# A change to a kernel

A Trainium2 kernel in Tile for eight cores. Each change is traced through the code before it is run; then its result is given, and at the end why.

## The reference

~~~python
import numpy as np
import jax
import jax.numpy as jnp
def _softmax(x, axis=-1):
    return jax.nn.softmax(x, axis=axis)
def _gelu(x):
    return jax.nn.gelu(x, approximate=True)
def _silu(x):
    return jax.nn.silu(x)
def _sigmoid(x):
    return jax.nn.sigmoid(x)
def _layernorm(x, axis=-1, eps=1e-05):
    m = jnp.mean(x, axis=axis, keepdims=True)
    v = jnp.var(x, axis=axis, keepdims=True)
    return (x - m) / jnp.sqrt(v + eps)
def _scatter_add(tgt, idx, src, axis=0):
    return tgt.at[idx].add(src)
def _segment_sum(src, seg, n):
    return jax.ops.segment_sum(src, seg, n)
kernel_name = 'mk_recurrent_d1_jaxref_r8_c731ec'
def setup_float32(seed: int=0):
    np.random.seed(seed)
    _w = jnp.asarray
    def _L0_attn_setup():
        import jax, jax.numpy as jnp
        from jax import lax
        import numpy as np
        D = 128
        H = 16
        DK = D // 2 // H
        DV = D // H
        GATE_NORM = 16.0
        SCALE = DK ** (-0.5)
        EPS = 1e-05
        def _split_heads(x, dh):
            B, L, _ = x.shape
            return x.reshape(B, L, H, dh).transpose(0, 2, 1, 3)
        def _gla_scan(q, k, v, log_gate):
            B = q.shape[0]
            qt = jnp.moveaxis(q, 2, 0)
            kt = jnp.moveaxis(k, 2, 0)
            vt = jnp.moveaxis(v, 2, 0)
            gt = jnp.exp(jnp.moveaxis(log_gate, 2, 0))
            def step(state, inp):
                qq, kk, vv, gg = inp
                state = state * gg[..., None] + kk[..., :, None] * vv[..., None, :]
                out = jnp.einsum('bhd,bhde->bhe', qq, state)
                return (state, out)
            init = jnp.zeros((B, H, DK, DV), dtype=q.dtype)
            _, outs = lax.scan(step, init, (qt, kt, vt, gt))
            return jnp.moveaxis(outs, 0, 2)
        key = jax.random.key(0)
        ks = jax.random.split(key, 10)
        s = 0.02
        return {'inputs': jax.random.normal(ks[0], (4, 512, D), dtype=jnp.float32), 'Wq': jax.random.normal(ks[1], (D, D // 2), dtype=jnp.float32) * s, 'Wk': jax.random.normal(ks[2], (D, D // 2), dtype=jnp.float32) * s, 'Wg1': jax.random.normal(ks[3], (D, 16), dtype=jnp.float32) * s, 'Wg2': jax.random.normal(ks[4], (16, D // 2), dtype=jnp.float32) * s, 'Wv': jax.random.normal(ks[5], (D, D), dtype=jnp.float32) * s, 'Wg': jax.random.normal(ks[6], (D, D), dtype=jnp.float32) * s, 'bg': jax.random.normal(ks[7], (D,), dtype=jnp.float32) * s, 'Wo': jax.random.normal(ks[8], (D, D), dtype=jnp.float32) * s}
    _L0_attn_in = _L0_attn_setup()
    def _L0_ffn_setup():
        import jax, jax.numpy as jnp
        import numpy as np
        HIDDEN = 128
        NUM_EXPERTS = 8
        TOP_K = 2
        key = jax.random.key(0)
        k_x, k_r, k_w1, k_w2 = jax.random.split(key, 4)
        x = jax.random.normal(k_x, (4, 256, HIDDEN), dtype=jnp.float32)
        router_w = jax.random.normal(k_r, (NUM_EXPERTS, HIDDEN), dtype=jnp.float32) * HIDDEN ** (-0.5)
        w1 = jax.random.normal(k_w1, (NUM_EXPERTS, HIDDEN, 2 * HIDDEN), dtype=jnp.float32) * HIDDEN ** (-0.5)
        w2 = jax.random.normal(k_w2, (NUM_EXPERTS, 2 * HIDDEN, HIDDEN), dtype=jnp.float32) * (2 * HIDDEN) ** (-0.5)
        return {'x': x, 'router_w': router_w, 'w1': w1, 'w2': w2}
    _L0_ffn_in = _L0_ffn_setup()
    _d = {'L0_attn_inputs': _L0_attn_in['inputs'], 'L0_attn_Wq': _L0_attn_in['Wq'], 'L0_attn_Wk': _L0_attn_in['Wk'], 'L0_attn_Wg1': _L0_attn_in['Wg1'], 'L0_attn_Wg2': _L0_attn_in['Wg2'], 'L0_attn_Wv': _L0_attn_in['Wv'], 'L0_attn_Wg': _L0_attn_in['Wg'], 'L0_attn_bg': _L0_attn_in['bg'], 'L0_attn_Wo': _L0_attn_in['Wo'], 'L0_ffn_router_w': _L0_ffn_in['router_w'], 'L0_ffn_w1': _L0_ffn_in['w1'], 'L0_ffn_w2': _L0_ffn_in['w2']}
    _x0 = _d['L0_attn_inputs']
    _d['L0_attn_inputs'] = jax.random.normal(jax.random.fold_in(jax.random.key(0), 1), (32, 256, 128), dtype=_x0.dtype)
    del _x0
    return _d
def reference_float32(L0_attn_inputs, L0_attn_Wq, L0_attn_Wk, L0_attn_Wg1, L0_attn_Wg2, L0_attn_Wv, L0_attn_Wg, L0_attn_bg, L0_attn_Wo, L0_ffn_router_w, L0_ffn_w1, L0_ffn_w2):
    def _L0_attn_ref(inputs, Wq, Wk, Wg1, Wg2, Wv, Wg, bg, Wo):
        import jax, jax.numpy as jnp
        from jax import lax
        import numpy as np
        D = 128
        H = 16
        DK = D // 2 // H
        DV = D // H
        GATE_NORM = 16.0
        SCALE = DK ** (-0.5)
        EPS = 1e-05
        def _split_heads(x, dh):
            B, L, _ = x.shape
            return x.reshape(B, L, H, dh).transpose(0, 2, 1, 3)
        def _gla_scan(q, k, v, log_gate):
            B = q.shape[0]
            qt = jnp.moveaxis(q, 2, 0)
            kt = jnp.moveaxis(k, 2, 0)
            vt = jnp.moveaxis(v, 2, 0)
            gt = jnp.exp(jnp.moveaxis(log_gate, 2, 0))
            def step(state, inp):
                qq, kk, vv, gg = inp
                state = state * gg[..., None] + kk[..., :, None] * vv[..., None, :]
                out = jnp.einsum('bhd,bhde->bhe', qq, state)
                return (state, out)
            init = jnp.zeros((B, H, DK, DV), dtype=q.dtype)
            _, outs = lax.scan(step, init, (qt, kt, vt, gt))
            return jnp.moveaxis(outs, 0, 2)
        B, L, _ = inputs.shape
        q = _split_heads(inputs @ Wq, DK)
        k = _split_heads(inputs @ Wk * SCALE, DK)
        kg = _split_heads(inputs @ Wg1 @ Wg2, DK)
        v = _split_heads(inputs @ Wv, DV)
        gate = jax.nn.silu(inputs @ Wg + bg)
        log_gate = jax.nn.log_sigmoid(kg) / GATE_NORM
        o = _gla_scan(q, k, v, log_gate)
        mu = jnp.mean(o, axis=-1, keepdims=True)
        var = jnp.var(o, axis=-1, keepdims=True)
        o = (o - mu) * lax.rsqrt(var + EPS)
        o = o.transpose(0, 2, 1, 3).reshape(B, L, D)
        return gate * o @ Wo
    def _L0_ffn_ref(x, router_w, w1, w2):
        import jax, jax.numpy as jnp
        import numpy as np
        HIDDEN = 128
        NUM_EXPERTS = 8
        TOP_K = 2
        bsz, seq, hidden = x.shape
        tokens = x.reshape(-1, hidden)
        logits = tokens @ router_w.T
        topk_vals, topk_idx = jax.lax.top_k(logits, TOP_K)
        weights = jax.nn.softmax(topk_vals, axis=-1)
        h = jnp.einsum('td,edf->etf', tokens, w1)
        h = jax.nn.gelu(h, approximate=False)
        out_all = jnp.einsum('etf,efd->etd', h, w2)
        out_ted = jnp.transpose(out_all, (1, 0, 2))
        gathered = jnp.take_along_axis(out_ted, topk_idx[:, :, None], axis=1)
        output = jnp.sum(weights[:, :, None] * gathered, axis=1)
        return output.reshape(bsz, seq, hidden)
    x = L0_attn_inputs
    xn = _layernorm(x, axis=-1)
    s = _L0_attn_ref(xn, L0_attn_Wq, L0_attn_Wk, L0_attn_Wg1, L0_attn_Wg2, L0_attn_Wv, L0_attn_Wg, L0_attn_bg, L0_attn_Wo)
    g = _silu(_L0_ffn_ref(xn, L0_ffn_router_w, L0_ffn_w1, L0_ffn_w2))
    x = x + s * g
    return x
_drawn_inputs = setup_float32
def setup_float32(seed=0):
    import zlib
    import numpy as np
    out = dict(_drawn_inputs(seed))
    spreads = {}
    factors = {'L0_attn_Wq': 8.0,
     'L0_attn_Wk': 8.0,
     'L0_attn_Wg1': 8.0,
     'L0_attn_Wg2': 8.0,
     'L0_attn_Wv': 8.0,
     'L0_attn_Wg': 8.0,
     'L0_attn_bg': 8.0,
     'L0_attn_Wo': 8.0,
     'L0_ffn_router_w': 8.0,
     'L0_ffn_w1': 8.0,
     'L0_ffn_w2': 8.0}
    for name, (base, spread) in spreads.items():
        noise = np.random.default_rng([zlib.crc32(name.encode()), seed]).standard_normal(out[name].shape)
        drawn = base * np.exp(spread * noise) if base else spread * noise
        out[name] = jnp.asarray(drawn.astype(out[name].dtype))
    for name, factor in factors.items():
        out[name] = (out[name] * factor).astype(out[name].dtype)
    return out
def setup_inputs():
    return {k: jnp.asarray(v).astype(jnp.bfloat16) for k, v in setup_float32(0).items()}
def reference(**inputs):
    out = reference_float32(**{k: v.astype(jnp.float32) for k, v in inputs.items()})
    return jax.tree.map(lambda v: v.astype(jnp.bfloat16), out)
~~~

## The kernel

This version passes the check below.

~~~python
import numpy as np
import ml_dtypes
from concourse import mybir, bass
from concourse.libnrt import PhysicalAddress
from concourse.replica_groups import logical_to_physical_core_id, get_dma_mask_from_physical
BF = mybir.dt.bfloat16
F32 = mybir.dt.float32
U32 = mybir.dt.uint32
I32 = mybir.dt.int32
A = mybir.AluOpType
AF = mybir.ActivationFunctionType
X = mybir.AxisListType.X
NE = 8
LN_EPS = 1e-5
GN_EPS = 1e-5
def input_shard_spec():
    return {"L0_attn_inputs": (("core_a", "core_b", "hbm"), None, None)}
def _constants():
    ident = np.eye(128, dtype=np.float32)
    rep = np.zeros((4, 4, 4, 4, 4, 4, 8), np.float32)
    for k in range(4):
        for h in range(4):
            for c in range(4):
                rep[k, h, c, c, k, h, :] = 1.0
    rep = np.tile(rep.reshape(64, 512), (2, 1))
    sel = np.zeros((4, 4, 8, 4, 8), np.float32)
    for h in range(4):
        sel[:, h, :, h, :] = np.eye(8, dtype=np.float32) - 0.125
    ctr = np.eye(128, dtype=np.float32) - 1.0 / 128
    rep = np.stack([rep * (np.arange(128) // 64 == s)[:, None] for s in range(2)], 1).reshape(128, 1024)
    full = np.concatenate([rep, sel.reshape(128, 32), ctr], axis=1)
    return ident.astype(ml_dtypes.bfloat16), full.astype(ml_dtypes.bfloat16)
ORDER = """
ms0:POOL st0:DVE xTt0:PE xTt1:PE pk1:POOL st1:DVE xTc0:ACT rw1:PE ln0:ACT xTc1:ACT wg1:PE rw2:DVE nb0:DVE
wg2:DVE ln1:ACT rw3:PE wuB:PE xna0:POOL rw4:DVE nb1:DVE xnb0:DVE xnb1:ACT lg:PE pv:POOL xna1:DVE wg3:PE
xnTt0:PE r1:DVE wg4:DVE xnTt1:PE pq:POOL r2:DVE wuC:PE pv1:POOL xnTc1:ACT pk0:POOL pv0:POOL xnTc0:ACT r3:DVE
v1m:PE qk1m:PE r4:ACT v1c:DVE v0m:PE qk1c:ACT q0m:PE r5a:DVE v0c:DVE kg1:PE d1s:DMA r5b:POOL ab1:ACT kg0:PE
q0c:DVE pz:POOL kvm1:PE e11:ACT ms1:POOL ab0:DVE l11:ACT d0s:DMA r6:PE kvm0:PE e10:ACT r7:DVE gl1:DVE vc1:ACT
dwd:DMA l10:ACT kv01:DVE vc0:ACT coll:POOL dk1:DMA H06:PE gl0:DVE gh1:ACT dv1:DMA kv00:DVE gh0:ACT go1:POOL
H02:PE dk0:DMA tab1:ACT go0:POOL gm12:PE dv0:DMA dwb00:DMA gm01:PE dq1:DMA gm00:PE G06:ACT sc01:DVE dq0:DMA
dwb01:DMA H15:PE G02:ACT sc00:DVE dwb11:DMA gm13:PE dwb10:DMA G15:ACT H11:PE kv13:DVE kv12:POOL H14:PE G11:ACT
kv11:DVE sc13:DVE gm02:PE G14:ACT kv10:POOL H00:PE sc12:DVE gm10:PE G00:ACT kv03:POOL H04:PE kv02:DVE H03:PE
G04:ACT sc10:DVE W02:POOL gm03:PE G03:ACT H07:PE sc03:DVE Z0:PE G07:ACT H05:PE qs13:POOL sc02:DVE H10:PE
G05:ACT Z1:PE qs12:POOL qs03:DVE G10:ACT qs01:DVE gm11:PE W00:DVE H16:PE qs00:POOL th0:ACT qs10:DVE H01:PE
qs02:DVE G16:ACT gz0:DVE Y00:PE W04:POOL W07:DVE G01:ACT O0:PE sc11:DVE H12:PE sq0:ACT H17:PE G12:ACT W06:POOL
Y02:PE n00:DVE H13:PE G17:ACT qs11:DVE n10:DVE W03:DVE Y07:PE th1:ACT n20:DVE O1:PE W01:DVE oe0:ACT W17a:POOL
Y03:PE n40:DVE sq1:ACT W05:DVE Y04:PE G13:ACT n50:POOL n01:DVE W14a:POOL Y06:PE n60:DVE n11:DVE n80:DVE
tab2:ACT Y01:PE n21:DVE gr0:DVE W13:POOL Y05:PE n41:DVE og0:DVE W10:DVE ot0:PE ye0:ACT n51:DVE oc0:ACT W12:DVE
Y10:PE si0:ACT sp0:PE n61:DVE W11:POOL gz1:DVE Y12:PE se0:ACT W15a:DVE Y13:PE oe1:ACT sg0:DVE n81:DVE Y17a:PE
fin0:DVE Y14a:PE gr1:DVE Y15a:PE W15b:POOL Y11:PE og1:DVE W16a:DVE ot1:PE W17b:DVE send0:POOL oc1:ACT W14b:DVE
Y15b:PE Y16a:PE W16b:DVE sp1:PE si1a:ACT Y17b:PE sg1a:DVE Y14b:PE Y16b:PE fin1a:DVE si1b:ACT send1a:POOL
sg1b:DVE fin1b:DVE send1:POOL
""".split()
def kernel(tc, ins, outs):
    nc = tc.nc
    out = outs[0] if isinstance(outs, (list, tuple)) else outs
    w = {k.replace("L0_attn_", "").replace("L0_ffn_", "f_"): v for k, v in ins.items()}
    c_id, c_rest = _constants()
    idram = nc.inline_tensor(c_id, name="ident")
    cdram = nc.inline_tensor(c_rest, name="consts")
    PE, V, S_, G, D = nc.tensor, nc.vector, nc.scalar, nc.gpsimd, nc.sync
    ENG = {"DVE": V, "POOL": G}
    with (
        tc.sbuf_pool(name="sb", bufs=1) as sb,
        tc.sbuf_pool(name="wk", bufs=2) as wk,
        tc.psum_pool(name="ps", bufs=1) as ps,
        tc.tile_pool(name="dr", bufs=1, space=bass.MemoryType.DRAM) as dr,
        tc.manual_schedule(),
    ):
        P = {}
        def bank(key, dt=F32, shape=(128, 512), tag="m", bufs=3):
            P[key] = ps.tile(list(shape), dt, name=tag, tag=tag, bufs=bufs)
            return P[key]
        def T(name, shape, dt=BF):
            return sb.tile(list(shape), dt, name=name)
        tord = lambda ap: ap.rearrange("q (p j) -> q j p", j=4)
        nat = lambda ap: ap.rearrange("q (j p) -> q j p", j=4)
        vh = lambda t: t.rearrange("p j (v h) -> p j v h", v=8)
        b8 = lambda ap: ap.unsqueeze(2).to_broadcast([128, 8, 8])
        flat = lambda t: t.rearrange("p c t -> p (c t)")
        flat3 = lambda t: t.rearrange("d a b c -> d (a b c)")
        rows = lambda a: a.rearrange("(r c) t -> r (c t)", c=4)
        recv = [T(f"recv{i}", (128, 8, 512)) for i in range(2)]
        fin = [T(f"fin{i}", (128, 4, 128)) for i in range(2)]
        xt = T("xt", (128, 2, 4, 128))
        ident = T("ident", (128, 128))
        cst = T("cst", (128, 1184))
        rep = cst[:, 0:1024].rearrange("p (s c q) -> p s c q", s=2, c=4)
        sel = cst[:, 1024:1056]
        ctr = cst[:, 1056:1184]
        wkk = T("wkk", (128, 64))
        wv = T("wv", (128, 128))
        wq = T("wq", (128, 64))
        wg1 = T("wg1", (128, 16))
        wg2 = T("wg2", (16, 64))
        rw = T("rw", (8, 128))
        w1s = T("w1s", (128, NE, 256))
        w2s = T("w2s", (128, NE, 2, 128))
        wg = T("wg", (128, 128))
        bg = T("bg", (1, 128))
        wgp = T("wgp", (128, 128))
        bgp = T("bgp", (1, 128))
        wo = T("wo", (128, 128))
        ones = T("ones", (1, 128))
        warm = T("warm", (128, 512))
        wkr = T("wkr", (128, 2, 4, 4, 8))
        wvr = T("wvr", (128, 2, 4, 4, 8))
        wqkp = T("wqkp", (128, 2, 64))
        wvp = T("wvp", (128, 128))
        st = T("st", (128, 8, 6), F32)
        mv = T("mv", (128, 8, 2), F32)
        rstd = T("rstd", (128, 8), F32)
        nb = T("nb", (128, 8), F32)
        lnv = T("lnv", (128, 8), F32)
        xn = T("xn", (128, 2, 4, 128))
        xT = T("xT", (128, 2, 512))
        xnT = T("xnT", (128, 2, 512))
        rwT = T("rwT", (128, 8))
        rT = T("rT", (128, 2, 8))
        wg1T = T("wg1T", (16, 128))
        w12 = T("w12", (128, 64))
        ab = [T(f"ab{u}", (128, 256), F32) for u in range(2)]
        gl = [T(f"gl{u}", (128, 256), F32) for u in range(2)]
        gf = [T(f"gf{u}", (128, 256), F32) for u in range(2)]
        ghi = [T(f"ghi{u}", (128, 256)) for u in range(2)]
        glo = [T(f"glo{u}", (128, 256)) for u in range(2)]
        ls = T("ls", (128, 8, 8), F32)
        mx = T("mx", (128, 8, 8), F32)
        le = T("le", (128, 8, 8), F32)
        ge = T("ge", (128, 8, 8), F32)
        dd = T("dd", (128, 8), F32)
        wr = T("wr", (128, 2, 8, 4))
        wT = T("wT", (64, 128))
        wb = T("wb", (128, 2, 8, 512))
        vr = [T(f"vr{u}", (128, 4, 512)) for u in range(2)]
        kr = [T(f"kr{u}", (128, 4, 512)) for u in range(2)]
        qr = [T(f"qr{u}", (128, 4, 512)) for u in range(2)]
        qkv = T("qkv", (128, 4, 512))
        S = [T(f"S{u}", (128, 4, 512)) for u in range(2)]
        hb = {}
        sq = [T(f"sq{u}", (128, 4, 128), F32) for u in range(2)]
        sqa = T("sqa", (128, 4, 4, 16), F32)
        sqb = T("sqb", (128, 4, 2, 16), F32)
        th = [T(f"th{u}", (128, 4, 128)) for u in range(2)]
        gz = [T(f"gz{u}", (128, 4, 128)) for u in range(2)]
        gr = [T(f"gr{u}", (128, 4, 128)) for u in range(2)]
        og = [T(f"og{u}", (128, 4, 128)) for u in range(2)]
        ob = [T(f"ob{u}", (128, 4, 128)) for u in range(2)]
        se = T("se", (128, 4, 128))
        ogT = [T(f"ogT{u}", (128, 4, 128)) for u in range(2)]
        nv = [T(f"nv{u}", (128, 4, 16), F32) for u in range(2)]
        nr = [T(f"nr{u}", (128, 4, 16), F32) for u in range(2)]
        na = [T(f"na{u}", (128, 4, 16), F32) for u in range(2)]
        npp = [T(f"np{u}", (128, 4, 16), F32) for u in range(2)]
        nrb = [T(f"nrb{u}", (128, 4, 16)) for u in range(2)]
        ye = T("ye", (128, 4, 128), F32)
        g2 = [T(f"g2{u}", (128, 4, 128)) for u in range(2)]
        sg = [T(f"sg{u}", (128, 4, 128)) for u in range(2)]
        dq = [dr.tile([2, 128, 512], BF, name=f"dq{u}") for u in range(2)]
        wd = dr.tile([64, 128], BF, name="wd")
        xs = w["inputs"].rearrange("(u s) l d -> u (s l) d", u=2)
        for u in range(2):
            D.dma_start(out=xt[:, u], in_=xs[u].rearrange("(p j) d -> p j d", j=4))
        S_.dma_start(out=ident[:], in_=idram[:, :])
        S_.preload_act_table_set("natural_log_exp_and_others")
        G.dma_start(out=wv[:], in_=w["Wv"][:, :])
        G.dma_start(out=wkk[:], in_=w["Wk"][:, :])
        D.dma_start(out=rw[:], in_=w["f_router_w"][:, :])
        D.dma_start(out=wg1[:], in_=w["Wg1"][:, :])
        D.dma_start(out=wg2[:], in_=w["Wg2"][:, :])
        D.dma_start(out=cst[:], in_=cdram[:, :])
        D.dma_start(out=wq[:], in_=w["Wq"][:, :])
        D.dma_start(out=w1s[:], in_=w["f_w1"].rearrange("e d f -> d e f"))
        D.dma_start(out=wg[:], in_=w["Wg"][:, :])
        D.dma_start(out=bg[:], in_=w["bg"][:].unsqueeze(0))
        D.dma_start(out=wo[:], in_=w["Wo"].rearrange("(h v) d -> v h d", v=8))
        D.dma_start(out=w2s[:], in_=w["f_w2"].rearrange("e (p i) d -> p e i d", i=2))
        V.memset(ones[:], 1.0)
        V.memset(warm[:], 0.0)
        wp = [ps.tile([128, 2, 512], F32, name=f"wp{i}", tag="h", bufs=2) for i in range(1)]
        X_ = {}
        def warm_up(n):
            for _ in range(n):
                PE.matmul(wp[0][:, 0], warm[:, 0:128], warm[:], start=True, stop=True)
        warm_up(5)
        X_["wuB"] = lambda e: warm_up(2)
        X_["wuC"] = lambda e: warm_up(2)
        def step(*names):
            def deco(f):
                for n in names:
                    X_[n] = f
                return f
            return deco
        def transposes(key, src):
            tp = bank(key, BF, (128, 4, 128))
            for j in range(4):
                PE.transpose(tp[:, j], src[:, j], ident[:])
        def evac(e, dst, src, scale=1.0):
            if e == "ACT":
                S_.activation(dst, src, AF.Copy, scale=scale)
            elif scale == 1.0:
                V.tensor_copy(dst, src)
            else:
                V.tensor_scalar(dst, src, scale, None, A.mult)
        k4 = wkk[:].rearrange("d (h c k) -> d c k h", h=4, c=4)
        v4 = wv[:].rearrange("d (h c v) -> d c h v", h=4, c=4)
        for c in range(2):
            X_[f"pk{c}"] = lambda e, c=c: G.tensor_copy(wkr[:, c], k4[:, c].unsqueeze(3).to_broadcast([128, 4, 4, 8]))
            X_[f"pv{c}"] = lambda e, c=c: G.tensor_copy(wvr[:, c], v4[:, c].unsqueeze(1).to_broadcast([128, 4, 4, 8]))
        @step("pq")
        def _(e):
            for i, t in enumerate((wq, wkk)):
                G.tensor_copy(wqkp[:, i].rearrange("d (k s) -> d k s", k=4), t[:].rearrange("d (s k) -> d k s", k=4))
        @step("pz")
        def _(e):
            for d, s in ((wgp, wg), (bgp, bg)):
                G.tensor_copy(d[:].rearrange("p (v h) -> p v h", v=8), s[:].rearrange("p (h v) -> p v h", v=8))
        @step("pv")
        def _(e):
            for h in range(4):
                G.tensor_copy(wvp[:, h * 32:h * 32 + 32].rearrange("d (v c) -> d v c", c=4), wv[:, h * 32:h * 32 + 32].rearrange("d (c v) -> d v c", c=4))
        for u in range(2):
            X_[f"xTt{u}"] = lambda e, u=u: transposes(f"xT{u}", xt[:, u])
            X_[f"xTc{u}"] = lambda e, u=u: evac(e, xT[:, u].rearrange("p (j t) -> p j t", j=4), P[f"xT{u}"][:])
            X_[f"xnTt{u}"] = lambda e, u=u: transposes(f"xnT{u}", xn[:, u])
            X_[f"xnTc{u}"] = lambda e, u=u: evac(e, xnT[:, u].rearrange("p (j t) -> p j t", j=4), P[f"xnT{u}"][:])
            def f_st(e, u=u):
                for j in range(4):
                    V.bn_stats(st[:, u * 4 + j], xt[:, u, j])
                for j in range(4):
                    V.bn_aggr(mv[:, u * 4 + j], st[:, u * 4 + j])
            X_[f"st{u}"] = f_st
            def f_ln(e, u=u):
                s4 = slice(u * 4, u * 4 + 4)
                S_.activation(lnv[:, s4], mv[:, s4, 1], AF.Ln, bias=LN_EPS)
                S_.activation(rstd[:, s4], lnv[:, s4], AF.Exp, scale=-0.5)
            X_[f"ln{u}"] = f_ln
            def f_nb(e, u=u):
                s4 = slice(u * 4, u * 4 + 4)
                V.scalar_tensor_tensor(nb[:, s4], mv[:, s4, 0], -1.0, rstd[:, s4], A.mult, A.mult)
            X_[f"nb{u}"] = f_nb
            for h, js in (("a", (0, 1)), ("b", (2, 3))):
                def f_xn(e, u=u, js=js):
                    for j in js:
                        k = u * 4 + j
                        if e == "ACT":
                            S_.activation(xn[:, u, j], xt[:, u, j], AF.Identity, bias=nb[:, k:k + 1], scale=rstd[:, k:k + 1])
                        else:
                            ENG[e].tensor_scalar(xn[:, u, j], xt[:, u, j], rstd[:, k:k + 1], nb[:, k:k + 1], A.mult, A.add)
                X_[f"xn{h}{u}"] = f_xn
            def f_kg(e, u=u):
                kg = bank(f"kg{u}", F32, (128, 256))
                xsq = xnT[:, u].rearrange("d (j s p) -> d s j p", j=4, s=2)
                for s in range(2):
                    PE.matmul(kg[s * 64:(s + 1) * 64], w12[:], xsq[:, s], start=True, stop=True)
            X_[f"kg{u}"] = f_kg
            def f_ab(e, u=u):
                if e == "ACT":
                    S_.activation(ab[u][:], P[f"kg{u}"][:], AF.Abs)
                else:
                    V.tensor_scalar(ab[u][:].bitcast(U32), P[f"kg{u}"][:].bitcast(U32), 0x7FFFFFFF, None, A.bitwise_and)
            X_[f"ab{u}"] = f_ab
            X_[f"e1{u}"] = lambda e, u=u: S_.activation(ab[u][:], ab[u][:], AF.Exp, scale=-1.0)
            X_[f"l1{u}"] = lambda e, u=u: S_.activation(ab[u][:], ab[u][:], AF.Ln, bias=1.0)
            def f_gl(e, u=u):
                V.scalar_tensor_tensor(tord(gl[u][:]), nat(P[f"kg{u}"][:]), 0.0, nat(ab[u][:]), A.min, A.subtract)
                V.memset(gl[u][:, 0:1], -1e6)
            X_[f"gl{u}"] = f_gl
            def f_gh(e, u=u):
                S_.activation(ghi[u][:], gl[u][:], AF.Exp, scale=1.0 / 16)
                S_.activation(gf[u][:], gl[u][:], AF.Exp, scale=1.0 / 16)
            X_[f"gh{u}"] = f_gh
            X_[f"go{u}"] = lambda e, u=u: ENG[e].tensor_tensor(glo[u][:], gf[u][:], ghi[u][:], A.subtract)
        X_["rw1"] = lambda e: PE.transpose(bank("rw1", BF, (128, 8))[:], rw[:], ident[0:8, 0:8])
        X_["rw2"] = lambda e: V.tensor_copy(rwT[:], P["rw1"][:])
        X_["rw3"] = lambda e: PE.matmul(bank("rw3", F32, (128, 8))[:], ctr, rwT[:], start=True, stop=True)
        @step("rw4")
        def _(e):
            V.tensor_copy(rT[:, 0], P["rw3"][:])
            V.tensor_tensor(rT[:, 1], P["rw3"][:], rT[:, 0], A.subtract)
        X_["wg1"] = lambda e: PE.transpose(bank("wg1", BF, (16, 128))[:], wg1[:], ident[:])
        X_["wg2"] = lambda e: V.tensor_copy(wg1T[:], P["wg1"][:])
        X_["wg3"] = lambda e: PE.matmul(bank("wg3", F32, (128, 64))[:], wg1T[:], wg2[:], start=True, stop=True)
        X_["wg4"] = lambda e: V.tensor_copy(w12[:].rearrange("d (k s) -> d k s", k=4), P["wg3"][:].rearrange("d (s k) -> d k s", k=4))
        @step("lg")
        def _(e):
            lg = bank("lg", F32, (128, 8, 8), "y", 1)
            for u in range(2):
                for j in range(4):
                    for i in range(2):
                        PE.matmul(lg[:, u * 4 + j], xT[:, u, j * 128:(j + 1) * 128], rT[:, i], start=(u == 0 and j == 0 and i == 0), stop=(i == 1), skip_group_check=True)
        X_["r1"] = lambda e: V.tensor_tensor(ls[:], P["lg"][:], b8(rstd[:]), A.mult)
        @step("r2")
        def _(e):
            for k in range(8):
                V.max(mx[:, k], ls[:, k])
            V.tensor_tensor(ge[:], ls[:], b8(mx[:, :, 1]), A.is_ge)
        @step("r3")
        def _(e):
            ENG[e].tensor_tensor(dd[:], mx[:, :, 1], mx[:, :, 0], A.subtract)
            ENG[e].tensor_tensor(le[:], ls[:], b8(mx[:, :, 0]), A.subtract)
        @step("r4")
        def _(e):
            S_.activation(dd[:], dd[:], AF.Exp)
            S_.activation(le[:], le[:], AF.Exp)
        @step("r5a")
        def _(e):
            V.tensor_scalar(dd[:], dd[:], 1.0, None, A.add)
            V.reciprocal(dd[:], dd[:])
        @step("r5b")
        def _(e):
            ENG[e].tensor_tensor(ge[:], ge[:], le[:], A.mult)
            ENG[e].tensor_tensor(wr[:].rearrange("p u e j -> p u j e"), ge[:].rearrange("p (u j) e -> p u j e", u=2),
                                 b8(dd[:]).rearrange("p (u j) e -> p u j e", u=2), A.mult)
        X_["r6"] = lambda e: PE.transpose(bank("r6", BF, (64, 128))[:], wr[:].rearrange("p u e j -> p (u e j)"), ident[:])
        X_["r7"] = lambda e: V.tensor_copy(wT[:], P["r6"][:])
        X_["dwd"] = lambda e: D.dma_start(out=wd[:], in_=wT[:])
        for u in range(2):
            for i in range(2):
                X_[f"dwb{u}{i}"] = lambda e, u=u, i=i: D.dma_start(out=wb[:, u, i * 4:i * 4 + 4].rearrange("p e t -> p (e t)"),
                                                                  in_=wd[u * 32 + i * 16:u * 32 + i * 16 + 16].rearrange("r p -> (r p)").partition_broadcast(128))
        for c in range(4):
            def f_kvm(e, c=c):
                p = bank(f"kv{c}", F32, (128, 2, 512), "h", 2)
                PE.matmul(p[:, 1], flat3(wvr[:, c]), xnT[:, 0], start=True, stop=True)
                PE.matmul(p[:, 0], flat3(wkr[:, c]), xnT[:, 0], start=True, stop=True)
            X_[f"kvm{c}"] = f_kvm
            X_[f"vc{c}"] = lambda e, c=c: S_.activation(vr[0][:, c], P[f"kv{c}"][:, 1], AF.Copy, scale=0.5)
            X_[f"kv0{c}"] = lambda e, c=c: V.tensor_tensor(tord(kr[0][:, c]), nat(P[f"kv{c}"][:, 0]), nat(vr[0][:, c]), A.mult)
            for u in range(2):
                if u == 1 or c > 1:
                    X_[f"kv{u}{c}"] = lambda e, u=u, c=c: ENG[e].tensor_tensor(kr[u][:, c], kr[u][:, c], vr[u][:, c], A.mult)
        for u in range(2):
            cs = slice((2, 0)[u], 4)
            ts = slice(cs.start * 512, 2048)
            X_[f"q0m" if u == 0 else "qk1m"] = lambda e, u=u: PE.matmul(bank(f"qk{u}")[:], wqkp[:].rearrange("d i f -> d (i f)"), xnT[:, u], start=True, stop=True)
            X_[f"q0c" if u == 0 else "qk1c"] = lambda e, u=u: evac(e, tord(qkv[:, 2 * u]), nat(P[f"qk{u}"][:]))
            X_[f"v{u}m"] = lambda e, u=u: PE.matmul(bank(f"v{u}")[:], wvp[:], xnT[:, u], start=True, stop=True)
            X_[f"v{u}c"] = lambda e, u=u: evac(e, tord(qkv[:, 2 * u + 1]), nat(P[f"v{u}"][:]), 0.5)
            X_[f"d{u}s"] = lambda e, u=u: D.dma_start(out=dq[u][:].rearrange("i p t -> p i t"), in_=qkv[:, 2 * u:2 * u + 2])
            X_[f"dk{u}"] = lambda e, u=u, cs=cs, ts=ts: D.dma_start(out=flat(kr[u][:, cs]), in_=rows(dq[u][0, 64:128])[:, ts].unsqueeze(1).to_broadcast([16, 8, ts.stop - ts.start]))
            X_[f"dv{u}"] = lambda e, u=u, cs=cs, ts=ts: D.dma_start(out=flat(vr[u][:, cs]), in_=rows(dq[u][1])[:, ts].unsqueeze(0).to_broadcast([4, 32, ts.stop - ts.start]))
            X_[f"dq{u}"] = lambda e, u=u: D.dma_start(out=flat(qr[u][:]), in_=rows(dq[u][0, 0:64]).unsqueeze(1).to_broadcast([16, 8, 2048]))
        X_["tab1"] = lambda e: S_.preload_act_table_set("gelu_and_others")
        X_["tab2"] = lambda e: S_.preload_act_table_set("silu_and_others")
        for u in range(2):
            for c in range(4):
                def f_gm(e, u=u, c=c):
                    gp = bank(f"g{u}{c}")
                    for s in range(2):
                        for i, t in enumerate((ghi, glo)):
                            PE.matmul(gp[:, s * 256:(s + 1) * 256], rep[:, s, c], t[u][:], start=(s == 0 and i == 0), stop=(i == 1), skip_group_check=True)
                X_[f"gm{u}{c}"] = f_gm
                X_[f"sc{u}{c}"] = lambda e, u=u, c=c: V.tensor_tensor_scan(S[u][:, c], P[f"g{u}{c}"][:], kr[u][:, c], 0.0, A.mult, A.add)
                X_[f"qs{u}{c}"] = lambda e, u=u, c=c: ENG[e].tensor_tensor(S[u][:, c], S[u][:, c], qr[u][:, c], A.mult)
            for x in range(NE):
                def f_H(e, u=u, x=x):
                    hp = bank(f"h{u}{x}", F32, (128, 2, 512), "h", 2)
                    for i in range(2):
                        PE.matmul(hp[:, i], w1s[:, x, i::2], xnT[:, u], start=True, stop=True)
                X_[f"H{u}{x}"] = f_H
                def f_G(e, u=u, x=x):
                    hb[u, x] = T(f"hb{u}{x}", (128, 2, 512))
                    S_.activation(hb[u, x][:], P[f"h{u}{x}"][:], AF.Gelu)
                X_[f"G{u}{x}"] = f_G
                parts = {"": (0, 4)} if u == 0 or x < 4 else {"a": (0, 2), "b": (2, 4)}
                for h, (j0, j1) in parts.items():
                    t = slice(j0 * 128, j1 * 128)
                    X_[f"W{u}{x}{h}"] = lambda e, u=u, x=x, t=t: ENG[e].tensor_tensor(
                        hb[u, x][:, :, t], hb[u, x][:, :, t], wb[:, u, x, t].unsqueeze(1).to_broadcast([128, 2, t.stop - t.start]), A.mult)
                    def f_Y(e, u=u, x=x, js=range(j0, j1)):
                        if x == 0:
                            bank(f"y{u}", F32, (128, 4, 128), "y", 1)
                        for i in range(2):
                            for j in js:
                                PE.matmul(P[f"y{u}"][:, j], hb[u, x][:, i, j * 128:(j + 1) * 128], w2s[:, x, i], start=(x == 0 and i == 0 and j == 0), stop=(i == 1), skip_group_check=True)
                    X_[f"Y{u}{x}{h}"] = f_Y
            def f_O(e, u=u):
                op = bank(f"o{u}", F32, (128, 4, 128))
                for j in range(4):
                    for c in range(4):
                        PE.matmul(op[:, j].rearrange("p (v h c) -> p c h v", h=4, c=4)[:, c], S[u][:, c, j::4], sel, start=(j == 0 and c == 0), stop=True, skip_group_check=True)
            X_[f"O{u}"] = f_O
            X_[f"sq{u}"] = lambda e, u=u: S_.activation(sq[u][:], P[f"o{u}"][:], AF.Square)
            def f_Z(e, u=u):
                zp = bank(f"z{u}", F32, (128, 4, 128))
                PE.matmul(zp[:], ones[:], bgp[:].unsqueeze(1).to_broadcast([1, 4, 128]), start=True, stop=False, skip_group_check=True)
                for j in range(4):
                    PE.matmul(zp[:, j], xnT[:, u, j * 128:(j + 1) * 128], wgp[:], start=False, stop=True, skip_group_check=True)
            X_[f"Z{u}"] = f_Z
            X_[f"th{u}"] = lambda e, u=u: S_.activation(th[u][:], P[f"z{u}"][:], AF.Tanh, scale=0.5)
            X_[f"gz{u}"] = lambda e, u=u: V.scalar_tensor_tensor(gz[u][:], th[u][:], 1.0, P[f"z{u}"][:], A.add, A.mult)
            def f_n0(e, u=u):
                s = vh(sq[u])
                if e == "DVE":
                    V.tensor_reduce(nv[u][:], s.rearrange("p j v h -> p j h v"), X, A.add)
                else:
                    G.tensor_tensor(sqa[:], s[:, :, 0:4], s[:, :, 4:8], A.add)
                    G.tensor_tensor(sqb[:], sqa[:, :, 0:2], sqa[:, :, 2:4], A.add)
                    G.tensor_tensor(nv[u][:], sqb[:, :, 0], sqb[:, :, 1], A.add)
            X_[f"n0{u}"] = f_n0
            f = 8 ** 0.5 / 2
            I = lambda t: t[:].bitcast(I32)
            X_[f"n1{u}"] = lambda e, u=u: ENG[e].tensor_scalar(nv[u][:], nv[u][:], 8 * GN_EPS, None, A.add)
            X_[f"n2{u}"] = lambda e, u=u: V.tensor_scalar(I(nr[u]), I(nv[u]), -0.5, float(0x5F3759DF), A.mult, A.add)
            X_[f"n4{u}"] = lambda e, u=u: ENG[e].tensor_tensor(na[u][:], nr[u][:], nr[u][:], A.mult)
            X_[f"n5{u}"] = lambda e, u=u: ENG[e].tensor_tensor(na[u][:], na[u][:], nv[u][:], A.mult)
            X_[f"n6{u}"] = lambda e, u=u: V.scalar_tensor_tensor(npp[u][:], na[u][:], -10.0 / 3, na[u][:], A.add, A.mult)
            X_[f"n8{u}"] = lambda e, u=u: V.scalar_tensor_tensor(nrb[u][:], npp[u][:], 5.0, nr[u][:], A.add, A.mult)
            X_[f"gr{u}"] = lambda e, u=u: ENG[e].tensor_tensor(vh(gr[u]), vh(gz[u]), nrb[u][:].unsqueeze(2).to_broadcast([128, 4, 8, 16]), A.mult)
            X_[f"oe{u}"] = lambda e, u=u: S_.activation(ob[u][:], P[f"o{u}"][:], AF.Copy, scale=0.375 * f)
            X_[f"og{u}"] = lambda e, u=u: ENG[e].tensor_tensor(og[u][:], ob[u][:], gr[u][:], A.mult)
            X_[f"ot{u}"] = lambda e, u=u: transposes(f"ot{u}", og[u])
            X_[f"oc{u}"] = lambda e, u=u: evac(e, ogT[u][:], P[f"ot{u}"][:])
            def f_sp(e, u=u):
                sp = bank(f"sp{u}", F32, (128, 4, 128))
                for j in range(4):
                    PE.matmul(sp[:, j], ogT[u][:, j], wo[:], start=(j == 0), stop=True, skip_group_check=True)
            X_[f"sp{u}"] = f_sp
        X_["ye0"] = lambda e: S_.copy(ye[:], P["y0"][:])
        X_["si0"] = lambda e: S_.activation(g2[0][:], ye[:], AF.Silu)
        X_["se0"] = lambda e: S_.copy(se[:], P["sp0"][:])
        X_["sg0"] = lambda e: ENG[e].tensor_tensor(sg[0][:], se[:], g2[0][:], A.mult)
        X_["fin0"] = lambda e: ENG[e].tensor_tensor(fin[0][:], sg[0][:], xt[:, 0], A.add)
        for i, x in enumerate("ab"):
            js = slice(2 * i, 2 * i + 2)
            X_[f"si1{x}"] = lambda e, js=js: S_.activation(g2[1][:, js], P["y1"][:, js], AF.Silu)
            X_[f"sg1{x}"] = lambda e, js=js: V.tensor_tensor(sg[1][:, js], P["sp1"][:, js], g2[1][:, js], A.mult)
            X_[f"fin1{x}"] = lambda e, js=js: V.tensor_tensor(fin[1][:, js], sg[1][:, js], xt[:, 1, js], A.add)
        X_["ms0"] = lambda e: ENG[e].memset(recv[0][:].bitcast(U32), 0)
        X_["ms1"] = lambda e: ENG[e].memset(recv[1][:].bitcast(U32), 0)
        orr = out.rearrange("(r u s) l d -> u r (s l d)", r=8, u=2)
        cc = None
        def send(n, u, js):
            src = fin[u][:, js].rearrange("p j d -> p (j d)")
            cols = slice(js.start * 128, js.stop * 128)
            for arm in tc.SwitchCoreId([mybir.EngineType.Pool, mybir.EngineType.SP]):
                rank = arm.logical % 8
                root = arm.logical - rank
                dphys = logical_to_physical_core_id(root, arm.node_id_4)
                if rank == 0:
                    if n == 0:
                        cc.wait_entry_barrier(synchronizes=[r[:] for r in recv])
                    tot = 0
                    for s in range(1, 8):
                        sphys = logical_to_physical_core_id(root + s, arm.node_id_4)
                        tot += bin(get_dma_mask_from_physical(sphys, dphys)).count("1")
                    cc.wait_inc(cc.sems[n], tot, acquire=[recv[u][:, :, cols]])
                    D.dma_start(out=orr[u][0].rearrange("(p f) -> p f", p=128)[:, cols], in_=src)
                    D.dma_start(out=orr[u][1:8].rearrange("r (p f) -> p r f", p=128)[:, :, cols], in_=recv[u][:, 1:8, cols])
                else:
                    pa = PhysicalAddress.from_phys(dphys, node_id=arm.node_id_4)
                    cc.remote_dma(recv[u][:, rank, cols], src, remote_sem=cc.sems[n], pid=pa.pnc, routing_id=pa.rid,
                                  dma_engine_mask=get_dma_mask_from_physical(int(arm) % 128, dphys))
        X_["send0"] = lambda e: send(0, 0, slice(0, 4))
        X_["send1a"] = lambda e: send(1, 1, slice(0, 2))
        X_["send1"] = lambda e: send(2, 1, slice(2, 4))
        names = [s.split(":") for s in ORDER]
        cut = [n for n, _ in names].index("coll")
        for n, e in names[:cut]:
            X_[n](e)
        with tc.collective(replica_groups=[list(range(8))], shared_outs=[r[:] for r in recv], sems=3) as cc:
            for n, e in names[cut + 1:]:
                X_[n](e)
~~~

## The check

Each version is built for the chip and then run in the instruction-level simulator with its race detector on. The run must end, and the outputs must be finite and agree with the reference within bounds. A version can fail by a data race, a semaphore race, a deadlock, NaN or inf, wrong values, a read of memory that it has not written, or a refusal by the build. The simulator fills memory that was never written with NaN and refuses most reads of bytes that still belong to an earlier tile. Tile gives a tile its slot at its first write; tiles of one tag take their slots in the order in which the code first writes them, while other ready work may be reordered; a deadlock over slots is found when the kernel is built.

## Change 1, to the kernel above

~~~diff
--- before.py
+++ after.py
@@ -5,6 +5,7 @@
 from concourse.replica_groups import logical_to_physical_core_id, get_dma_mask_from_physical
 BF = mybir.dt.bfloat16
 F32 = mybir.dt.float32
+F16 = mybir.dt.float16
 U32 = mybir.dt.uint32
 I32 = mybir.dt.int32
 A = mybir.AluOpType
@@ -28,28 +29,29 @@
         sel[:, h, :, h, :] = np.eye(8, dtype=np.float32) - 0.125
     ctr = np.eye(128, dtype=np.float32) - 1.0 / 128
     rep = np.stack([rep * (np.arange(128) // 64 == s)[:, None] for s in range(2)], 1).reshape(128, 1024)
-    full = np.concatenate([rep, sel.reshape(128, 32), ctr], axis=1)
-    return ident.astype(ml_dtypes.bfloat16), full.astype(ml_dtypes.bfloat16)
+    rest = np.concatenate([sel.reshape(128, 32), ctr], axis=1).astype(ml_dtypes.bfloat16)
+    full = np.concatenate([rep.astype(np.float16).view(np.uint16), rest.view(np.uint16)], axis=1)
+    return ident.astype(ml_dtypes.bfloat16), full.view(ml_dtypes.bfloat16)
 ORDER = """
-ms0:POOL st0:DVE xTt0:PE xTt1:PE pk1:POOL st1:DVE xTc0:ACT rw1:PE ln0:ACT xTc1:ACT wg1:PE rw2:DVE nb0:DVE
-wg2:DVE ln1:ACT rw3:PE wuB:PE xna0:POOL rw4:DVE nb1:DVE xnb0:DVE xnb1:ACT lg:PE pv:POOL xna1:DVE wg3:PE
-xnTt0:PE r1:DVE wg4:DVE xnTt1:PE pq:POOL r2:DVE wuC:PE pv1:POOL xnTc1:ACT pk0:POOL pv0:POOL xnTc0:ACT r3:DVE
-v1m:PE qk1m:PE r4:ACT v1c:DVE v0m:PE qk1c:ACT q0m:PE r5a:DVE v0c:DVE kg1:PE d1s:DMA r5b:POOL ab1:ACT kg0:PE
-q0c:DVE pz:POOL kvm1:PE e11:ACT ms1:POOL ab0:DVE l11:ACT d0s:DMA r6:PE kvm0:PE e10:ACT r7:DVE gl1:DVE vc1:ACT
-dwd:DMA l10:ACT kv01:DVE vc0:ACT coll:POOL dk1:DMA H06:PE gl0:DVE gh1:ACT dv1:DMA kv00:DVE gh0:ACT go1:POOL
-H02:PE dk0:DMA tab1:ACT go0:POOL gm12:PE dv0:DMA dwb00:DMA gm01:PE dq1:DMA gm00:PE G06:ACT sc01:DVE dq0:DMA
-dwb01:DMA H15:PE G02:ACT sc00:DVE dwb11:DMA gm13:PE dwb10:DMA G15:ACT H11:PE kv13:DVE kv12:POOL H14:PE G11:ACT
-kv11:DVE sc13:DVE gm02:PE G14:ACT kv10:POOL H00:PE sc12:DVE gm10:PE G00:ACT kv03:POOL H04:PE kv02:DVE H03:PE
-G04:ACT sc10:DVE W02:POOL gm03:PE G03:ACT H07:PE sc03:DVE Z0:PE G07:ACT H05:PE qs13:POOL sc02:DVE H10:PE
-G05:ACT Z1:PE qs12:POOL qs03:DVE G10:ACT qs01:DVE gm11:PE W00:DVE H16:PE qs00:POOL th0:ACT qs10:DVE H01:PE
-qs02:DVE G16:ACT gz0:DVE Y00:PE W04:POOL W07:DVE G01:ACT O0:PE sc11:DVE H12:PE sq0:ACT H17:PE G12:ACT W06:POOL
-Y02:PE n00:DVE H13:PE G17:ACT qs11:DVE n10:DVE W03:DVE Y07:PE th1:ACT n20:DVE O1:PE W01:DVE oe0:ACT W17a:POOL
-Y03:PE n40:DVE sq1:ACT W05:DVE Y04:PE G13:ACT n50:POOL n01:DVE W14a:POOL Y06:PE n60:DVE n11:DVE n80:DVE
-tab2:ACT Y01:PE n21:DVE gr0:DVE W13:POOL Y05:PE n41:DVE og0:DVE W10:DVE ot0:PE ye0:ACT n51:DVE oc0:ACT W12:DVE
-Y10:PE si0:ACT sp0:PE n61:DVE W11:POOL gz1:DVE Y12:PE se0:ACT W15a:DVE Y13:PE oe1:ACT sg0:DVE n81:DVE Y17a:PE
-fin0:DVE Y14a:PE gr1:DVE Y15a:PE W15b:POOL Y11:PE og1:DVE W16a:DVE ot1:PE W17b:DVE send0:POOL oc1:ACT W14b:DVE
-Y15b:PE Y16a:PE W16b:DVE sp1:PE si1a:ACT Y17b:PE sg1a:DVE Y14b:PE Y16b:PE fin1a:DVE si1b:ACT send1a:POOL
-sg1b:DVE fin1b:DVE send1:POOL
+ms0:POOL st0:DVE xTt0:PE xTt1:PE pv0:POOL xTc0:DVE ln0:ACT pv:POOL rw1:PE xTc1:ACT nb0:DVE st1:DVE xna0:POOL
+wg1:PE xnb0:ACT wuB:PE pv1:POOL wg2:DVE pq:POOL rw2:DVE ln1:ACT xnTt0:PE pk1:POOL wg3:PE rw3:PE nb1:DVE
+xnTc0:ACT wuC:PE pk0:POOL wg4:DVE xna1:DVE pz:POOL kg0:PE rw4:DVE xnb1:POOL q0m:PE ab0:ACT v0m:PE q0c:DVE
+lg:PE e10:ACT v0c:ACT xnTt1:PE r1:DVE kvm1:PE l10:ACT r2:DVE d0s:DMA xnTc1:ACT vc1:ACT gl0:DVE v1m:PE r3:POOL
+kg1:PE v1c:ACT qk1m:PE ab1:DVE kvm0:PE gh0:ACT qk1c:DVE Z0:PE e11:ACT kv01:DVE go0:POOL d1s:DMA l11:ACT H07:PE
+dv0:DMA vc0:ACT ms1:POOL gl1:DVE gm00:PE r4:ACT dk0:DMA kv00:DVE gh1:ACT dq0:DMA H16:PE r5a:DVE sc00:DVE
+tab1:ACT r5b:POOL gm01:PE go1:POOL dk1:DMA r6:PE r7:DVE gm03:PE sc01:DVE G16:ACT dwd:DMA dv1:DMA H00:PE
+G07:ACT kv02:POOL kv03:DVE gm02:PE sc03:DVE G00:ACT H04:PE coll:POOL qs01:POOL qs00:DVE H12:PE G04:ACT
+sc02:DVE gm11:PE th0:ACT qs03:POOL H15:PE G12:ACT gz0:DVE dwb00:DMA gm13:PE qs02:DVE dq1:DMA H06:PE G15:ACT
+dwb01:DMA O0:PE dwb11:DMA G06:ACT kv13:DVE kv10:POOL H05:PE kv11:DVE dwb10:DMA sc13:DVE H01:PE sq0:ACT
+kv12:POOL G05:ACT gm10:PE sc11:DVE G01:ACT W00:POOL H11:PE n00:DVE gm12:PE G11:ACT sc10:DVE H17:PE H10:PE
+G17:ACT qs11:POOL Y00:PE sc12:DVE G10:ACT H02:PE qs13:POOL Z1:PE qs10:DVE G02:ACT qs12:DVE H03:PE W06:DVE
+n10:POOL W01:POOL O1:PE th1:ACT n20:DVE W07:DVE G03:ACT H14:PE n40:DVE W05:DVE Y06:PE sq1:ACT W02:DVE Y07:PE
+G14:ACT W04:POOL n50:DVE H13:PE W03:DVE Y01:PE G13:ACT n60:DVE n01:DVE Y05:PE n80:DVE gz1:DVE oe0:ACT Y03:PE
+n11:POOL W14a:POOL tab2:ACT gr0:DVE Y02:PE n21:DVE og0:DVE Y04:PE W10:DVE n41:POOL ot0:PE n51:POOL ye0:ACT
+W13:DVE W17a:POOL oc0:ACT Y10:PE n61:DVE W11:DVE si0:ACT sp0:PE n81:DVE Y14a:PE W12:DVE se0:ACT gr1:POOL
+Y11:PE oe1:ACT sg0:DVE Y13:PE fin0:DVE W15b:POOL Y12:PE og1:DVE W16a:DVE ot1:PE W15a:DVE send0:POOL Y17a:PE
+oc1:ACT W14b:DVE Y16a:PE W17b:DVE Y15a:PE W16b:DVE sp1:PE si1a:ACT Y17b:PE sg1a:DVE Y14b:PE Y16b:PE fin1a:DVE
+Y15b:PE send1a:POOL si1b:ACT sg1b:DVE fin1b:DVE send1:POOL
 """.split()
 def kernel(tc, ins, outs):
     nc = tc.nc
~~~

### Trace

1. Hunks in order.
 - `F16 = mybir.dt.float16` is a new module name.
 - `_constants()`: the first 1024 columns of `full` now hold `rep.astype(np.float16).view(np.uint16)`. The last 160 (`sel` 32, `ctr` 128) hold bf16 bits. The whole array is returned by `full.view(ml_dtypes.bfloat16)`, shape still (128, 1184).
 - `ORDER` is rewritten: other positions, some other engines (`xTc0:DVE`, `xnb1:POOL`, `v0c:ACT`, `r3:POOL`, `gr1:POOL`), and a later `coll`. It touches PSUM tags `m` (3), `h` (2), `y` (1) and the `hb` tiles.
 - No hunk touches the kernel body.

2. `F16`: does any line use it? The printed body declares `cst = T("cst", (128, 1184))`, whose default is `dt=BF`, and `rep = cst[:, 0:1024].rearrange("p (s c q) -> p s c q", s=2, c=4)` with no `bitcast`. `ghi` and `glo` are `T(f"ghi{u}", (128, 256))`, also BF. The name is unused.

3. Layout of the constants: 1024 + 32 + 128 = 1184 uint16 columns, so `sel = cst[:, 1024:1056]` and `ctr = cst[:, 1056:1184]` still name their own bf16 bits. The DMA `cst[:] <- cdram[:, :]` is bf16 to bf16, so there is no cast and the bits arrive as written. The shape is fine. The dtype of the first 1024 columns is followed in step 4.

4. Which number does the PE see in `rep`? fp16 1.0 is 0x3C00 (exponent field 15, mantissa 0). The same bits as bf16 are 0 01111000 0000000: exponent 120, value 2^(120-127) = 1/128. Zero stays zero. So every 1.0 in `rep` is read as 0.0078125, and no NaN pattern arises.

5. Use of it: `PE.matmul(gp[:, s * 256:(s + 1) * 256], rep[:, s, c], t[u][:], ...)` over `ghi` and `glo`. For s = 0, c = 0, a gate 0.95 split into hi and lo should give 0.95; it gives 0.95/128 = 0.0074. The middle trip (c = 2) and the last (s = 1, c = 3) are scaled alike, since all ones of `rep` are equal. The scan `tensor_tensor_scan(S[u][:, c], P[f"g{u}{c}"][:], kr[u][:, c], 0.0, A.mult, A.add)` then multiplies the state by about 0.007 per token instead of about 0.95.

6. Does something later restore the factor 128? `gh` uses `scale=1.0 / 16`, which is GATE_NORM. `vc`/`v{u}c` use 0.5, which is the SCALE 4^(-0.5). `oe` uses `0.375 * f`, part of the inverse square root together with the half that the silu gate `gz` leaves out. None compensates. Group normalisation removes an overall scale of `o`, but the fault changes its direction: the sum over many earlier tokens collapses to nearly the current token's (q·k)v. The result reaches `fin` through `og`, `sp` and `sg`. With the weight factors of 8, `s` is of order 1 and the gate from the expert branch is well above 1, so the error is not hidden beside `xt`.

7. Can the new order deadlock first? Tag `m` must never have more than three live tiles when its next tile is first written.
 - Opening: at `wg1`, xT0 has been read by `xTc0`; at `xnTt0`, xT1 by `xTc1`; at `wg3`, rw1 by `rw2`; at `rw3`, wg1 by `wg2`.
 - `kg0 q0m v0m` fill three slots; `q0c` and `v0c` precede `xnTt1`, while kg0 waits for `gl0`. Strict rotation would put xnT1 in kg0's slot, and `gl0` stands after `xnTt1`. The old order had the same shape: `O1` is three after `Z1`, whose reader `gz1` comes much later. Slots come from the free pool, so q0's slot serves.
 - Middle: Z0, g01, r6 are live; `r7` precedes `gm03`; `sc01` precedes `gm02`. Then g11, g13, O0; `sc13` precedes `gm10`, `sc11` precedes `gm12`, and `sc10` and `sc12` precede `Z1`.
 - End: O0, Z1, O1 are live; `gz1` and `oe0` precede `ot0`; `oc0` precedes `sp0`.
 No wait needs a later entry of the list.

8. Tag `h`: `wuC`, the last writer of `wp`, precedes `kvm1` and `kvm0`. `H07` follows `vc1` and `kv01`; `H16` follows `vc0` and `kv00`; `H00` follows `G16`; `H04` follows `G07`; `H10` follows `G01` and `G11`; `H13` follows `G14`. Closed. Tag `y`: `r1` precedes `Y00`; all eight `Y0x` precede `ye0`, and `ye0` precedes `Y10`, which is the first Y1 entry, so `start` still comes first in that bank.

9. Are operands written before their first read?
 - Weights: `pv` before `v0m`, `pq` before `q0m`, `pz` before `Z0`, `pk1 pv1` before `kvm1`, `pk0` before `kvm0`.
 - `lg` follows `rw4`, `xTc0` and `xTc1`; `r1` follows `ln1`.
 - `kg0` follows `wg4` and `xnTc0`; `d1s` follows `v1c` and `qk1c`.
 - `kv02`, `kv03` precede `sc02`, `sc03`; all four `qs0x` precede `O0` and all four `qs1x` precede `O1`.
 - The `dwb` loads precede the first `W00`; the four `a` halves of Y1 precede `si1a`, and the `b` halves precede `si1b`.
 No gap found.

10. Engine legality: the Trainium skill's PSUM page says GpSimd cannot touch PSUM. The Pool entries `xnb1`, `r3`, `kv02`, `kv10`, `kv12`, `n11`, `n41`, `n51` and `gr1` take only SBUF tiles. `r3:POOL` and `gr1:POOL` go through `ENG[e]`. `v0c:ACT` and `xTc0:DVE` go through the two arms of `evac` and may read PSUM. Closed.

11. Collective: `ms0` and `ms1` precede `coll`, and every `send` follows it, so `cc` is bound when `send` runs. `send0`, `send1a`, `send1` keep their semaphores 0, 1, 2 and column ranges. Nothing new here.

12. Could the small gate give NaN? `n1` adds `8 * GN_EPS` before the bit-trick inverse square root, so a small variance stays positive. `gl[u][:, 0:1] = -1e6` still gives a gate of 0 at a sequence start. The values remain finite.

13. Weighing: the one fault found is the fp16 bit pattern of `rep` read as bf16, certain on every schedule and data-independent. The order closes on slots, reads and engines. The forecast is a run that ends, with finite outputs whose recurrent branch has its memory nearly erased by gates 128 times too small.

Verdict before the run: it gives wrong values (chance of passing: 3 in 100).

### Result

The version gave wrong values.

~~~text
AssertionError: relative error 1.222639e+00 > 2e-2
assert 1.222639169479616 < 0.02
~~~

## Trying a fix

Steps 4 and 5 of the trace found the fault; the relative error 1.222639 against the bound 0.02 is what it leaves. The patch reads `rep` as fp16, and declares `ghi` and `glo` in `F16` too, so that both matmul operands carry one dtype.

~~~diff
--- before.py
+++ after.py
@@ -88,5 +88,5 @@
         ident = T("ident", (128, 128))
         cst = T("cst", (128, 1184))
-        rep = cst[:, 0:1024].rearrange("p (s c q) -> p s c q", s=2, c=4)
+        rep = cst[:, 0:1024].bitcast(F16).rearrange("p (s c q) -> p s c q", s=2, c=4)
         sel = cst[:, 1024:1056]
         ctr = cst[:, 1056:1184]
@@ -125,6 +125,6 @@
         gl = [T(f"gl{u}", (128, 256), F32) for u in range(2)]
         gf = [T(f"gf{u}", (128, 256), F32) for u in range(2)]
-        ghi = [T(f"ghi{u}", (128, 256)) for u in range(2)]
-        glo = [T(f"glo{u}", (128, 256)) for u in range(2)]
+        ghi = [T(f"ghi{u}", (128, 256), F16) for u in range(2)]
+        glo = [T(f"glo{u}", (128, 256), F16) for u in range(2)]
         ls = T("ls", (128, 8, 8), F32)
         mx = T("mx", (128, 8, 8), F32)
~~~

The bits 0x3C00 are then read as 1.0, and the product restores the gate. Gates lie in 0 to 1, so fp16 cannot overflow, and `glo` keeps the rounding rest of `ghi`. Sizes stay at two bytes, so space and slots do not move. `sel` and `ctr` stay bf16. The risks left are the bitcast of a column slice and a fault of the new order behind the wrong values; both look small. Chance of passing: 91 in 100.

The patched version passed the check.

The pass confirms that reading `rep` as fp16, with `ghi` and `glo` in `F16`, gives right values and that the new `ORDER` brings no failure behind them; the patched version was not run on a chip. The patch cures the fault, adds no ordering and gives up no part of the change. No run tried the bitcast alone, so the need for `F16` gate tiles is unproven. The code shows no other place to mend.

## Why change 1 failed

The deciding rule comes from the code: a matmul reads an operand's bytes in the dtype of its access pattern, whatever format they were stored in. Before the change `_constants()` stored all 1184 columns as bf16, the dtype of `cst`, so writer and reader agreed without a bitcast.

A chip would compute wrong values too, as the wrong factor is in the data and operand types; not run there.

The trace in hindsight. The forecast was right. Steps 2 to 5 decided it, and their numbers hold when recounted.

Step 6's "of order 1" and "well above 1" were estimates without a sum; the size of the error bears out that nothing hid the fault. Step 7 rested on slots coming from the free pool; that both versions were built and ran to their values settles that no slot deadlock was met under this order. Steps 8 to 12 found no second fault, and the patched version, which keeps that order, passed.

To carry over. When a constant's stored bit format changes, follow it to each access pattern that reads it and check that the dtype of that read changed as well, by a bitcast or by the tile's own dtype. Look also at the dtype of the partner operand. A dtype name that is defined but never used is a cue that the reader's half is missing.
